# Forming the c12 + c22 operand of the FFN's second stage with an accumulating DMA into DRAM instead of a vector add, and re-deriving hs2

A Trainium2 kernel in raw Bass, reviewed for correctness before it was run.

## The reference

~~~python
import numpy as np
import jax
import jax.numpy as jnp
def _softmax(x, axis=-1):
    return jax.nn.softmax(x, axis=axis)
def _gelu(x):
    return jax.nn.gelu(x, approximate=True)
def _silu(x):
    return jax.nn.silu(x)
def _sigmoid(x):
    return jax.nn.sigmoid(x)
def _layernorm(x, axis=-1, eps=1e-05):
    m = jnp.mean(x, axis=axis, keepdims=True)
    v = jnp.var(x, axis=axis, keepdims=True)
    return (x - m) / jnp.sqrt(v + eps)
def _scatter_add(tgt, idx, src, axis=0):
    return tgt.at[idx].add(src)
def _segment_sum(src, seg, n):
    return jax.ops.segment_sum(src, seg, n)
kernel_name = 'mk_adaln_ffn_d1_seqx_r4_7f282e'
def setup_inputs(seed: int=0):
    np.random.seed(seed)
    _w = jnp.asarray
    def _rec_inputs():
        import jax
        import jax.numpy as jnp
        _rk = jax.random.key(seed)
        x = -7.109e-05 + 0.9999 * jax.random.normal(jax.random.fold_in(_rk, 1), (32, 64, 1024), jnp.float32)
        _lenS = 64 - jax.random.randint(jax.random.fold_in(_rk, 7), (32,), 0, max(1, 64 // 4) + 1, jnp.int32)
        _lenS2 = 64 - jax.random.randint(jax.random.fold_in(_rk, 8), (32,), 0, max(1, 64 // 4) + 1, jnp.int32)
        itok_B_0_15 = jax.random.randint(jax.random.fold_in(_rk, 11), (32,), 0, 16, jnp.int32)
        return (x, itok_B_0_15)
    x, itok_B_0_15 = _rec_inputs()
    def _L0_cond_setup():
        import jax, jax.numpy as jnp
        import numpy as np
        B, C, T = (64, 64, 1024)
        S, D = (16, 64)
        key = jax.random.key(seed)
        k1, k2, k3 = jax.random.split(key, 3)
        x = jax.random.normal(k1, (B, C, T), dtype=jnp.float32)
        condition = jax.random.randint(k2, (B,), 0, S, dtype=jnp.int64)
        bound = float(np.sqrt(6.0 / C))
        weights = jax.random.uniform(k3, (S, C, D), dtype=jnp.float32, minval=-bound, maxval=bound)
        return {'x': x, 'condition': condition, 'weights': weights}
    _L0_cond_all = _L0_cond_setup()
    _L0_cond_in = {k: v for k, v in _L0_cond_all.items() if k in ('weights',)}
    del _L0_cond_all
    def _L0_ffn_setup():
        import jax, jax.numpy as jnp
        import numpy as np
        B, S, D, F = (4, 512, 1024, 4096)
        key = jax.random.key(seed)
        k = jax.random.split(key, 5)
        scale_in = 1.0 / np.sqrt(D)
        scale_out = 1.0 / np.sqrt(F)
        return {'input': jax.random.normal(k[0], (B, S, D), dtype=jnp.float32), 'inter_w': jax.random.normal(k[1], (D, F), dtype=jnp.float32) * scale_in, 'inter_b': jax.random.normal(k[2], (F,), dtype=jnp.float32) * 0.02, 'output_w': jax.random.normal(k[3], (F, D), dtype=jnp.float32) * scale_out, 'output_b': jax.random.normal(k[4], (D,), dtype=jnp.float32) * 0.02}
    _L0_ffn_all = _L0_ffn_setup()
    _L0_ffn_in = {k: v for k, v in _L0_ffn_all.items() if k in ('inter_w', 'inter_b', 'output_w', 'output_b')}
    del _L0_ffn_all
    return {'x': x, 'itok_B_0_15': itok_B_0_15, 'L0_cond_weights': _L0_cond_in['weights'], 'L0_ffn_inter_w': _L0_ffn_in['inter_w'], 'L0_ffn_inter_b': _L0_ffn_in['inter_b'], 'L0_ffn_output_w': _L0_ffn_in['output_w'], 'L0_ffn_output_b': _L0_ffn_in['output_b']}
def reference(x, itok_B_0_15, L0_cond_weights, L0_ffn_inter_w, L0_ffn_inter_b, L0_ffn_output_w, L0_ffn_output_b):
    import jax
    import jax.numpy as jnp
    def _L0_cond_ref(x, condition, weights):
        import jax, jax.numpy as jnp
        import numpy as np
        B, C, T = (64, 64, 1024)
        S, D = (16, 64)
        W = weights[condition]
        return jnp.einsum('bct,bcd->bdt', x, W)
    def _L0_ffn_ref(input, inter_w, inter_b, output_w, output_b):
        import jax, jax.numpy as jnp
        import numpy as np
        B, S, D, F = (4, 512, 1024, 4096)
        h = jax.nn.gelu(jnp.einsum('bsd,df->bsf', input, inter_w) + inter_b, approximate=True)
        out = jnp.einsum('bsf,fd->bsd', h, output_w) + output_b
        return out
    x = x + _L0_ffn_ref(_L0_cond_ref(x, itok_B_0_15, L0_cond_weights), L0_ffn_inter_w, L0_ffn_inter_b, L0_ffn_output_w, L0_ffn_output_b)
    return x
_drawn_inputs = setup_inputs
def setup_inputs(seed=0):
    import zlib
    import numpy as np
    out = dict(_drawn_inputs(seed))
    spreads = {}
    factors = {'L0_ffn_inter_b': 5.585, 'L0_ffn_output_b': 3.976}
    for name, (base, spread) in spreads.items():
        noise = np.random.default_rng([zlib.crc32(name.encode()), seed]).standard_normal(out[name].shape)
        drawn = base * np.exp(spread * noise) if base else spread * noise
        out[name] = jnp.asarray(drawn.astype(out[name].dtype))
    for name, factor in factors.items():
        out[name] = (out[name] * factor).astype(out[name].dtype)
    return out
~~~

## The kernel before

This version passed the check below.

Parts that the change does not touch are left out, as marked.

~~~python
from contextlib import ExitStack
import concourse.bass as bass
from concourse import mybir
F32 = mybir.dt.float32
F32R = mybir.dt.float32r
I32 = mybir.dt.int32
ALU = mybir.AluOpType
ACT = mybir.ActivationFunctionType
P = 128
BANK = 512
KIB = 1024
BASE = 1152
PRODUCTS = 7
FRESH = (0, 1, 5)
ROLE = (0, 1, 0, 1, 0, 1, 0)
def build(nc, x, itok, cond_w, w1, b1, w2, b2, out):
    B, C, D = x.shape
    SETS = cond_w.shape[0]
    F = w1.shape[1]
    PER = P // C
    PASSES = 2
    TILES = B // PER // PASSES
    KB = D // P
    KH = KB // 2
    GROUP = 512
    NG = F // GROUP
    PAIRS = 2 * NG
    CHUNKS = 2 * PRODUCTS
    S1STEPS = NG * CHUNKS
    S2STEPS = PAIRS * PRODUCTS
    STEPS = S1STEPS + S2STEPS
    RING = 3
    LAG = 5
    WARM = 11
    HRING = 4
    TB = 4
# ... lines 37 to 42 left out
    h_mem = nc.dram_tensor("h_mem", [PASSES, PRODUCTS, NG, P, 2 * BANK], F32, kind="Internal").ap()
    y_raw_mem = nc.dram_tensor("y_raw_mem", [KH, P, 4, BANK], F32, kind="Internal").ap()
    y_mem = nc.dram_tensor("y_mem", [PRODUCTS, P, 2, KH, BANK], F32, kind="Internal").ap()
    with ExitStack() as ctx:
        def at(name, kib, shape, dt=F32):
            return nc.alloc_sbuf_tensor_at(name, [P, *shape], dt, offset=BASE + int(kib * KIB))
        def sem(name):
            return ctx.enter_context(nc.semaphore(name))
# ... lines 51 to 59 left out
        b21 = y_whole[5]
        t2_y = t4_y = y_whole[6]
        w1_raw = [at("w1_raw0", 112, [KB, GROUP]), at("w1_raw1", 128, [KB, GROUP])]
        c11, c12, c22, c21 = (at(n, 144 + 4 * i, [2, BANK]) for i, n in enumerate(("c11", "c12", "c22", "c21")))
        acc = at("acc", 128, [TILES, D])
        x1 = [at(f"x1_{j}", k, [D]) for j, k in enumerate((128, 132, 136, 140, 156, 216, 200, 184))]
        lhs = [at(f"lhs{i}", 160 + 4 * i, [2, BANK], F32R) for i in range(RING)]
        rhs = [at(f"rhs{i}", 172 + 4 * i, [2, BANK], F32R) for i in range(RING)]
        s4_w, s1_w, s2_w = (at(n, 172 + 4 * i, [KH, 2 * P]) for i, n in enumerate(("s4_w", "s1_w", "s2_w")))
        x0 = at("x0", 172, [TILES, D])
        y1_stage = [at(f"y1_stage{i}", 188 + 4 * i, [KB, P]) for i in range(2)]
        h_raw = [at(f"h_raw{i}", 184 + 4 * i, [2, BANK]) for i in range(HRING)]
        hs1, hs2, hs3, hs4 = (at(f"hs{i + 1}", 200 + 4 * i, [2, BANK]) for i in range(4))
        y1_in = at("y1_in", 184, [4, BANK])
        y1_out = [at(f"y1_out{i}", 192 + 4 * i, [2, BANK], F32R) for i in range(2)]
        cond_all = at("cond_all", 204, [SETS, C])[0:C]
        wdiag = at("wdiag", 208, [PASSES * TILES, P])
        b2_all = at("b2_all", 216, [D])
        b1_rows = at("b1_rows", 220, [P])
        b1_col = at("b1_col", 220.5, [F // P])
        itok_sb = at("itok_sb", 221, [B], I32)
        ones = at("ones", 96, [2 * P])
        table_ahead = at("table_ahead", 221.25, [8])
        ps = ctx.enter_context(nc.psum_tensor("ps", [P, 8, BANK], F32))
        itok_in = sem("itok_in")
        cond_in = sem("cond_in")
        b1_in = sem("b1_in")
        b2_in = sem("b2_in")
        x0_in = [sem(f"x0_in{j}") for j in range(TILES)]
        x0_half = [sem(f"x0_half{j}") for j in range(2)]
        x1_in = [sem(f"x1_in{j}") for j in range(TILES)]
        x_in = [sem(f"x_in{j}") for j in range(TILES)]
        w1_in = [[sem(f"w1_in{i}{k}") for k in range(2)] for i in range(2)]
        w2_in = {q: [sem(f"w2_in{q}{i}") for i in range(2)] for q in ("11", "12", "22", "21")}
        h_in = [sem(f"h_in{i}") for i in range(HRING)]
        y1_staged = [sem(f"y1_staged{i}") for i in range(2)]
        a11_in = sem("a11_in")
        y1_back = sem("y1_back")
        y1_kept = [sem(f"y1_kept{i}") for i in range(2)]
        y_in = [sem(f"y_in{i}") for i in range(PRODUCTS)]
        c11_kept, c21_kept, c22_kept = sem("c11_kept"), sem("c21_kept"), sem("c22_kept")
        hs_kept = [sem(f"hs_kept{i + 1}") for i in range(4)]
        out_kept = [sem(f"out_kept{i}") for i in range(5)]
        out_done, out_ended = sem("out_done"), sem("out_ended")
        ones_made = sem("ones_made")
        wdiag_zero = sem("wdiag_zero")
        picked = [sem(f"picked_{e}") for e in ("pool", "act", "dve")]
        picked1 = sem("picked1")
        s_made = [sem(f"s_made{i + 1}") for i in range(4)]
        t_made = [sem(f"t_made{i + 1}") for i in range(4)]
        cond_done = sem("cond_done")
        cond1_done = sem("cond1_done")
        step_done = sem("step_done")
        tile_done = sem("tile_done")
        kept_act = sem("kept_act")
        y1_taken = sem("y1_taken")
        y_hi = sem("y_hi")
        lhs_hi = sem("lhs_hi")
        rhs_hi = sem("rhs_hi")
        s1_copied = sem("s1_copied")
        p5_copied = sem("p5_copied")
        s2_copied = sem("s2_copied")
        c11_gelu, c12_gelu, c21_gelu, c22_gelu = (sem(f"{n}_gelu") for n in ("c11", "c12", "c21", "c22"))
        y1_hi = sem("y1_hi")
        b1_ready = sem("b1_ready")
        kept_dve = sem("kept_dve")
        y_t = sem("y_t")
        y_split = sem("y_split")
        lhs_lo = sem("lhs_lo")
        rhs_lo = sem("rhs_lo")
        c11_added, c12_added, c22_added = (sem(f"{n}_added") for n in ("c11", "c12", "c22"))
        hs_made = [sem(f"hs_made{i + 1}") for i in range(4)]
        b2_added = sem("b2_added")
        acc_added = sem("acc_added")
        y1_t = sem("y1_t")
        y1_split = sem("y1_split")
        block = ctx.enter_context(nc.Block())
        def blk(b):
            return slice(b * P, (b + 1) * P)
        def step1(h, g, c):
            return h * STEPS + g * CHUNKS + c
        def step2(h, j, q=0):
            return h * STEPS + S1STEPS + j * PAIRS + q
# ... lines 143 to 154 left out
            return (raw[:, 0:KH, lo], s1_w[:, :, lo], s2_w[:, :, lo], s4_w[:, :, lo],
                    raw[:, 0:KH, hi], raw[:, KH:KB, lo], raw[:, KH:KB, hi])[i]
        def split1(s, part):
            return lhs[s % RING][:, part, :].rearrange("p (k f) -> p k f", k=KH)
        def w2_part(j, q):
            return (W11, W11, W11, W22, W12, W21, W21)[j][:, pair_of(j, q), :]
        def h_part(j, q):
            n = j * NG + q // 2
            return n % HRING, h_raw[n % HRING][:, q % 2, :]
        def y1_item(g, c):
            slot = 6 * (g - 1) + c // 2 - 1
            kb, i = divmod(slot, PRODUCTS + 2)
            return kb * PRODUCTS + i - 2 if 0 < g < NG - 1 and c in range(2, CHUNKS, 2) and i >= 2 else None
        BEHIND = (1, 1, 3, 3, 5, 5, 7, 9)
        def which(engine, i):
            return engine.value_load(itok_sb[0:1, i:i + 1], min_val=0, max_val=SETS - 1)
        def pick(i, number):
            j, s = divmod(i, PER)
            rows = slice(s * C, (s + 1) * C)
            return wdiag[rows, j:j + 1, rows], cond_all[:, bass.ds(number, 1), :]
        QUARTER = ((0, 0), (1, 1), (0, 1), (0, 1), (1, 1), (0, 0), (1, 0))
        ENDS = (slice(0, BANK // 2), slice(BANK // 2, BANK))
        ADDED = (2 * PRODUCTS - 1) * 2
        @block.sync
        def _(sp):
            def load_w1(h, g):
                i = g % 2
                n = h * NG + g
                if n >= 2 and g >= 2:
                    sp.wait_ge(lhs_lo, step1(h, g - 2, CHUNKS))
                for k in range(2):
                    cols = slice(0, GROUP)
                    if n == 0 and k == 0:
                        sp.dma_start(w1_raw[0][:, 0:KH, 0:2 * P], w1_v[:, 0:KH, 0:2 * P]).then_inc(a11_in, 16)
                        cols = slice(2 * P, GROUP)
                    sp.dma_start(w1_raw[i][:, k * KH:(k + 1) * KH, cols],
                                 w1_v[:, k * KH:(k + 1) * KH, g * GROUP + cols.start:g * GROUP + cols.stop]).then_inc(w1_in[i][k], 16)
            def keep(h, product, g, tile, done):
                sp.dma_start(h_mem[h, product, g], tile[:].rearrange("p b t -> p (b t)")).then_inc(done, 16)
            def keep_rest(h, g):
                n = h * NG + g + 1
                sp.wait_ge(hs_made[0], n)
                keep(h, 1, g, hs1, hs_kept[0])
                sp.wait_ge(c11_gelu, 2 * n)
                keep(h, 0, g, c11, c11_kept)
                if g == NG - 1:
                    load_h(h, HRING)
                if (h, g) == (0, 0):
                    for i in range(2):
                        sp.wait_ge(y1_staged[i], 32 * TB)
                    sp.dma_start(y1_in[:], y_raw_mem[0]).then_inc(y1_back, 16)
                sp.wait_ge(hs_made[2], n)
                keep(h, 4, g, hs3, hs_kept[2])
                sp.wait_ge(c21_gelu, 2 * n)
                keep(h, 5, g, c21, c21_kept)
                if g == NG - 1:
                    load_h(h, HRING + 1)
                sp.wait_ge(hs_made[1], n)
                keep(h, 2, g, hs2, hs_kept[1])
                sp.wait_ge(hs_made[3], n)
                keep(h, 3, g, hs4, hs_kept[3])
            def load_h(h, n):
                j, i = divmod(n, NG)
                g = (i + NG // 2) % NG if j == PRODUCTS - 1 else i
                kept = (c11_kept, hs_kept[0], hs_kept[1], hs_kept[3], hs_kept[2], c21_kept, c22_kept)[j]
                sp.wait_ge(kept, 16 * (h * NG + g + 1))
                if n >= HRING:
                    sp.wait_ge(lhs_lo, step2(h, 0, 2 * (n - HRING) + 2))
                elif h > 0:
                    sp.wait_ge(lhs_lo, step2(h - 1, PRODUCTS))
                else:
                    sp.wait_ge(y1_kept[n % 2], 16 * KH * PRODUCTS // 2)
                sp.dma_start(h_raw[n % HRING][:].rearrange("p b t -> p (b t)"), h_mem[h, j, g]).then_inc(h_in[n % HRING], 16)
            def load_w2(q, half):
                k, n = int(q[0]) - 1, int(q[1]) - 1
                tile = {"11": W11, "12": W12, "22": W22, "21": W21}[q]
                for b in range(2):
                    gs = slice(half * NG // 2, (half + 1) * NG // 2)
                    pairs = slice(half * NG + b, (half + 1) * NG, 2)
                    sp.dma_start(tile[:, pairs, :], w2_v[k, b][:, gs, n * BANK:(n + 1) * BANK]).then_inc(w2_in[q][half], 16)
            def keep_y1(item):
                kb, i = divmod(item, PRODUCTS)
                sp.wait_ge(y1_split, item + 1)
                sp.dma_start(y_mem[i][:, :, kb, :], y1_out[item % 2][:].bitcast(F32)).then_inc(y1_kept[item % 2], 16)
# ... lines 239 to 264 left out
                                 y1_stage[j % 2][:, k * KH:(k + 1) * KH, :]).then_inc(y1_staged[j % 2], 16)
                if j == TB:
                    load_w1(0, 1)
            for h in range(PASSES):
                for g in range(NG):
                    if g + 1 < NG and (h, g) != (0, 0):
                        if (h, g) == (1, 0):
                            sp.wait_ge(out_kept[0], 16)
                            sp.wait_ge(out_kept[1], 16)
                        load_w1(h, g + 1)
                    if g > 0:
                        keep_rest(h, g - 1)
                    if (h, g) == (0, 2):
                        sp.dma_start(b2_all[:], b2.partition_broadcast(P)).then_inc(b2_in, 16)
                    if h == 0:
                        for c in range(CHUNKS):
                            if y1_item(g, c) is not None:
                                keep_y1(y1_item(g, c))
                    if g == NG - 1:
                        for n in range(HRING):
                            load_h(h, n)
                        sp.wait_ge(step_done, step1(h, g, 4))
                        for half in range(2):
                            load_w2("11", half)
                        sp.wait_ge(step_done, step1(h, g, 8))
                        for half in range(2):
                            load_w2("12", half)
                    sp.wait_ge(c22_gelu, 2 * (h * NG + g + 1))
                    keep(h, 6, g, c22, c22_kept)
                keep_rest(h, NG - 1)
                for n in range(HRING + 2, PRODUCTS * NG):
                    load_h(h, n)
                    if n == 6:
                        sp.wait_ge(lhs_lo, step1(h, NG - 1, CHUNKS))
                        for j in range(TB):
                            load_x(h, j)
                    if n == 7:
                        sp.wait_ge(c11_kept, 16 * (h + 1) * NG)
                        sp.wait_ge(c21_kept, 16 * (h + 1) * NG)
                        sp.wait_ge(c22_kept, 16 * (h + 1) * NG)
                        sp.wait_ge(hs_made[3], (h + 1) * NG)
                        for j in range(TB, TILES):
                            load_x(h, j)
                    if n == 8:
                        sp.wait_ge(step_done, step1(h, NG - 1, 12))
                        for half in range(2):
                            load_w2("22", half)
                    if n == 12:
                        sp.wait_ge(step_done, step1(h, NG - 1, CHUNKS))
                        for half in range(2):
                            load_w2("21", half)
                    if h == 0:
                        if n == 44:
                            sp.wait_ge(t_made[2], PAIRS)
                            sp.wait_ge(rhs_lo, rhs_n(h, 4))
                            load_y(4)
                            load_y(5)
                        if n == 46:
                            sp.wait_ge(rhs_lo, rhs_n(h, 5))
                            load_y(2)
                            load_y(3)
                        if n == 52:
                            sp.wait_ge(t_made[3], PAIRS)
                            load_y(0)
                            load_y(1)
                    if n == 45:
                        sp.wait_ge(b2_added, (h + 1) * TILES)
                        sp.wait_ge(acc_added, (h * PRODUCTS + 4) * 2)
                        store(h, 3, out_kept[0] if h == 0 else out_done)
                    if n == 47:
                        sp.wait_ge(acc_added, (h * PRODUCTS + 5) * 2)
                        store(h, 4, out_kept[2] if h == 0 else out_done)
                    if n == 54:
                        sp.wait_ge(acc_added, (h * PRODUCTS + 6) * 2)
                        store(h, 5, out_kept[1] if h == 0 else out_done)
                if h == 0:
                    sp.wait_ge(rhs_lo, rhs_n(h, 6, PAIRS // 2))
                    load_w1(1, 0)
                    m, n = QUARTER[6]
                    cols = slice(n * BANK, (n + 1) * BANK)
                    for u in range(2):
                        sp.wait_ge(acc_added, PRODUCTS * 2 - 1 + u)
                        rows = slice(4 * m + 2 * u, 4 * m + 2 * u + 2)
                        sp.dma_start(out_tok[0, :, rows, cols], acc[:, rows, cols]).then_inc(out_kept[3 + u], 16)
                    load_y(6)
            m, n = QUARTER[6]
            for tb in range(TB):
                sp.wait_ge(acc_added, ADDED + 2 + tb)
                cols = slice(n * BANK, (n + 1) * BANK) if tb < TB - 1 else ENDS[0]
                sp.dma_start(out_tok[1, :, 4 * m + tb, cols], acc[:, 4 * m + tb, cols]).then_inc(out_done, 16)
            for i in range(5):
                sp.wait_ge(out_kept[i], 16)
            sp.wait_ge(out_done, 16 * (3 + TB))
            sp.wait_ge(out_ended, 16)
        @block.gpsimd
        def _(pool):
            nc.gpsimd.memset(wdiag[0:C, :, C:P], 0.0).then_inc(wdiag_zero, 1)
            nc.gpsimd.memset(wdiag[C:P, :, 0:C], 0.0).then_inc(wdiag_zero, 1)
            pool.wait_ge(itok_in, 16)
            number = which(pool, 0)
            pool.wait_ge(cond_in, 32)
            for i in range(0, TILES * PER, 3):
                to, of = pick(i, which(pool, i) if i > 0 else number)
                nc.gpsimd.tensor_copy(to, of).then_inc(picked[0], 1)
            pool.wait_ge(picked[0], 6)
            def picks1(first_j, end_j):
                for i in range((TILES + first_j) * PER, (TILES + end_j) * PER):
                    to, of = pick(i, which(pool, i))
                    nc.gpsimd.tensor_copy(to, of).then_inc(picked1, 1)
                pool.wait_ge(picked1, end_j * PER)
            picks1(0, TILES)
            for h in range(PASSES):
                for g in range(NG):
                    n = h * NG + g
                    raw = w1_raw[g % 2]
                    a11, a12 = raw[:, 0:KH, 0:2 * P], raw[:, KH:KB, 0:2 * P]
                    a21, a22 = raw[:, 0:KH, 2 * P:4 * P], raw[:, KH:KB, 2 * P:4 * P]
                    if n == 0:
                        pool.wait_ge(a11_in, 16)
                    for k in range(2):
                        pool.wait_ge(w1_in[g % 2][k], 16 * (n // 2 + 1))
                    if (h, g) == (0, 1):
                        pool.wait_ge(y_split, 2 * PRODUCTS)
                    if g > 0:
                        pool.wait_ge(lhs_lo, step1(h, g - 1, 4))
                    elif h > 0:
                        pool.wait_ge(step_done, step2(h - 1, PRODUCTS, -2))
                    else:
                        pool.wait_ge(cond_done, KB)
                        pool.wait_ge(lhs_lo, 2)
                    nc.gpsimd.tensor_tensor(s1_w[:], a21, a22, ALU.add).then_inc(s_made[0], 1)
                    if g > 0:
                        pool.wait_ge(lhs_lo, step1(h, g - 1, 6))
                    elif h > 0:
                        pool.wait_ge(step_done, step2(h - 1, PRODUCTS, -1))
                    else:
                        pool.wait_ge(lhs_lo, 4)
                    pool.wait_ge(s_made[0], n + 1)
                    nc.gpsimd.tensor_tensor(s2_w[:], s1_w[:], a11, ALU.subtract).then_inc(s_made[1], 1)
                    if g > 0:
                        pool.wait_ge(lhs_lo, step1(h, g - 1, 8))
                    elif h > 0:
                        pool.wait_ge(step_done, step2(h - 1, PRODUCTS))
                    else:
                        pool.wait_ge(lhs_lo, 6)
                    pool.wait_ge(s_made[1], n + 1)
                    nc.gpsimd.tensor_tensor(s4_w[:], a12, s2_w[:], ALU.subtract).then_inc(s_made[3], 1)
                    nc.gpsimd.tensor_tensor(a21, a11, a21, ALU.subtract).then_inc(s_made[2], 1)
        @block.tensor
        def _(pe):
            def cond(n):
                for j in range(n * TB, (n + 1) * TB):
                    pe.wait_ge(x0_half[j] if j < 2 else x0_in[j], 16)
                    for e in range(3):
                        pe.wait_ge(picked[e], len(range(e, PER * (j + 1), 3)))
                    for kb in range(KB):
                        if j < 2 and kb == KH:
                            pe.wait_ge(x0_in[j], 16)
                        if j == TB:
                            pe.wait_ge(kept_dve if kb % 2 else kept_act, kb // 2 + 1)
                        last = nc.tensor.matmul(ps[:, kb, blk(j - n * TB)], x0[:, j, blk(kb)], wdiag[:, j, :],
                                                start=True, stop=True)
                        if j == n * TB + TB - 1:
                            last.then_inc(cond_done, 1)
            def cond1(j):
                pe.wait_ge(x1_in[j], 16)
                pe.wait_ge(picked1, PER * (j + 1))
                if j < 2:
                    pe.wait_ge(kept_act, KB)
                    pe.wait_ge(kept_dve, KB)
                else:
                    pe.wait_ge(y1_taken, 2 * (j - 1))
                for kb in range(KB):
                    last = nc.tensor.matmul(ps[:, 4 + 2 * (j % 2) + kb // KH, blk(kb % KH)], x1[j][:, blk(kb)],
                                            wdiag[:, TILES + j, :], start=True, stop=True)
                    if kb % KH == KH - 1:
                        last.then_inc(cond1_done, 1)
            def first(h, g, c):
                i, p = divmod(c, 2)
                s, n = step1(h, g, c), h * NG + g
                bank = bank1(h, g, ROLE[i], p)
                if i == 0 and g >= 2:
                    pe.wait_ge(c21_gelu, 2 * (n - 2) + p + 1)
                elif i == 0 and h > 0:
                    pe.wait_ge(acc_added, (PRODUCTS if g else PRODUCTS - 1) * 2)
                elif i == 0 and g == 0:
                    pe.wait_ge(kept_dve if p else kept_act, KH + 1)
                elif i == 0:
                    pe.wait_ge(y1_taken, 2 * TILES)
                if i == 1 and h == 0 and g == 0:
# ... lines 455 to 531 left out
        def _(act):
# ... lines 533 to 567 left out
                act.wait_ge(step_done, step1(h, g, c) + 1)
                role = ROLE[c // 2]
                nc.scalar.activation(to[:, p, :], ps[:, bank1(h, g, role, p), :], ACT.Copy).then_inc(copied, 1)
            def gelu(g, m, p, tile, of, made):
                nc.scalar.activation(tile[:, p, :], of, ACT.Gelu_apprx_tanh,
                                     bias=b1_col[:, 4 * g + 2 * m + p:4 * g + 2 * m + p + 1]).then_inc(made, 1)
            def gelu_c11(h, g, p):
                act.wait_ge(c11_added, 2 * (h * NG + g) + p + 1)
                gelu(g, 0, p, c11, c11[:, p, :], c11_gelu)
            def gelu_c21(h, g, p):
                n = h * NG + g
                act.wait_ge(step_done, step1(h, g, 12 + p) + 1)
                if g > 0 and p == 0:
                    act.wait_ge(c21_kept, 16 * n)
                    act.wait_ge(hs_made[3], n)
                gelu(g, 1, p, c21, ps[:, bank1(h, g, 0, p), :], c21_gelu)
            def trail(h, g, c):
                if c == 0:
                    gelu_c11(h, g, 0)
                if c == 1:
                    gelu_c11(h, g, 1)
                    gelu_c21(h, g, 0)
                if c == 2:
                    gelu_c21(h, g, 1)
            def within(h, g, c):
                n = h * NG + g
                if (h, g, c) == (0, 0, 10):
                    act.wait_ge(b1_ready, P // 32)
                if c in (4, 5):
                    p = c - 4
                    if g > 0 and p == 0:
                        act.wait_ge(c11_kept, 16 * n)
                        act.wait_ge(hs_made[1], n)
                    if (h, g, p) == (1, 0, 0):
                        act.wait_ge(out_kept[2], 16)
                        act.wait_ge(out_kept[3], 16)
                    copy1(h, g, p, p, c11, s1_copied)
                if c in (6, 7):
                    p = c - 6
                    if g > 0 and p == 0:
                        act.wait_ge(c22_kept, 16 * n)
                    if (h, g, p) == (1, 0, 0):
                        act.wait_ge(out_kept[4], 16)
                    copy1(h, g, 2 + p, p, c22, p5_copied)
                if c in (8, 9):
                    copy1(h, g, c - 4, c - 8, c12, s2_copied)
                if c in (10, 11):
                    p = c - 10
                    act.wait_ge(c12_added, 2 * n + p + 1)
                    gelu(g, 0, p, c12, c12[:, p, :], c12_gelu)
                if c in (12, 13):
                    p = c - 12
                    act.wait_ge(c22_added, 2 * n + p + 1)
                    gelu(g, 1, p, c22, c22[:, p, :], c22_gelu)
            def high2(h, j, q):
                s, r = step2(h, j, q), (j * PAIRS + q) % RING
                pair = pair_of(j, q)
                half = pair * 2 // PAIRS
                slot, of = h_part(j, q)
                act.wait_ge(step_done, s - RING + 1)
                act.wait_ge(h_in[slot], 16 * ((h * PRODUCTS * NG + j * NG + q // 2) // HRING + 1))
                nc.scalar.activation(lhs[s % RING][:, 0, :], of, ACT.Copy).then_inc(lhs_hi, 1)
                if j == 0:
                    act.wait_ge(w2_in["11"][half], 32 * (h + 1))
                elif j == 3:
                    act.wait_ge(w2_in["22"][half], 32 * (h + 1))
                elif j == 5:
                    act.wait_ge(w2_in["21"][half], 32 * (h + 1))
                else:
                    act.wait_ge(t_made[{1: 0, 2: 1, 4: 2, 6: 3}[j]], h * PAIRS + pair + 1)
                nc.scalar.activation(rhs[r][:, 0, :], w2_part(j, q), ACT.Copy).then_inc(rhs_hi, 1)
            def y1_high(kb, i):
                item = kb * PRODUCTS + i
                if i == 0:
                    act.wait_ge(y1_back, 16 * (kb + 1))
                if i in (1, 2, 4, 6):
                    act.wait_ge(y1_t, 4 * kb + {1: 1, 2: 2, 4: 3, 6: 4}[i])
                if item >= 2:
                    act.wait_ge(y1_kept[item % 2], 16 * (item // 2))
                nc.scalar.activation(y1_out[item % 2][:, 0, :], y1_in[:, (0, 0, 0, 3, 1, 2, 2)[i], :], ACT.Copy).then_inc(y1_hi, 1)
            act.dma_start(cond_all[:, SETS // 2:SETS], cond_sets[:, SETS // 2:SETS]).then_inc(cond_in, 16)
            act.dma_start(itok_sb[0:1], itok.rearrange("(o b) -> o b", o=1)).then_inc(itok_in, 16)
            act.dma_start(b1_rows[0:F // P], b1.rearrange("(a p) -> a p", p=P)).then_inc(b1_in, 16)
            act.wait_ge(ones_made, 1)
            nc.scalar.activation(table_ahead[:, 0:1], ones[:, 0:1], ACT.Gelu_apprx_tanh)
            act.wait_ge(itok_in, 16)
            number = which(act, 1)
# ... lines 655 to 685 left out
                        high2(h, j, q)
                        if j == 0:
                            trail(h, NG - 1, q)
            act.wait_ge(acc_added, ADDED + TB + 2)
            act.dma_start(out_tok[1, :, TILES - 1, ENDS[1]], acc[:, TILES - 1, ENDS[1]]).then_inc(out_ended, 16)
        @block.vector
        def _(dve):
            def y_keep(n):
                for kb in range(1, KB, 2):
                    dve.wait_ge(cond_done, n * KB + kb + 1)
                    to = ((b11, b12), (b21, b22))[kb // KH][n]
                    nc.vector.tensor_copy(to[:, kb % KH, :], ps[:, kb, :]).then_inc(kept_dve, 1)
            def y_low(i):
                whole = (b11, t1_y, t2_y, b22, t3_y, b21, t4_y)[i]
                for u in range(2):
                    dve.wait_ge(y_hi, 2 * i + u + 1)
                    half = slice(2 * u, 2 * u + 2)
                    nc.vector.tensor_tensor(y[i][:, 1, half, :], whole[:, half, :], y[i][:, 0, half, :].bitcast(F32),
                                            ALU.subtract).then_inc(y_split, 1)
            def y_sum(to, a, b):
                for u in range(2):
                    half = slice(2 * u, 2 * u + 2)
                    nc.vector.tensor_tensor(to[:, half], a[:, half], b[:, half], ALU.subtract).then_inc(y_t, 1)
            def low1(h, g, c):
                s = step1(h, g, c)
                dve.wait_ge(lhs_hi, s + 1)
                nc.vector.tensor_tensor(split1(s, 1), w1_part(h, g, c), split1(s, 0).bitcast(F32),
                                        ALU.subtract).then_inc(lhs_lo, 1)
            def add1(h, g, c, p, tile, added):
                dve.wait_ge(step_done, step1(h, g, c) + 1)
                bank = bank1(h, g, ROLE[c // 2], p)
                nc.vector.tensor_tensor(tile[:, p, :], ps[:, bank, :], tile[:, p, :], ALU.add).then_inc(added, 1)
            def add_c11(h, g, p):
                dve.wait_ge(s1_copied, 2 * (h * NG + g) + p + 1)
                add1(h, g, 10 + p, p, c11, c11_added)
            def combine(to, a, b, op, made):
                nc.vector.tensor_tensor(to[:], a[:], b[:], op).then_inc(made, 1)
            def trail(h, g, c):
                n = h * NG + g + 1
                if c == 0:
                    add_c11(h, g, 1)
                    dve.wait_ge(c12_gelu, 2 * n)
                    dve.wait_ge(c22_gelu, 2 * n)
                    if n > 1:
                        dve.wait_ge(hs_kept[0], 16 * (n - 1))
                    combine(hs1, c12, c22, ALU.add, hs_made[0])
                if c == 2:
                    dve.wait_ge(c11_gelu, 2 * n)
                    if n > 1:
                        dve.wait_ge(hs_kept[2], 16 * (n - 1))
                    combine(hs3, c11, c12, ALU.subtract, hs_made[2])
                if c == 3:
                    dve.wait_ge(hs_made[0], n)
                    if n > 1:
                        dve.wait_ge(hs_kept[1], 16 * (n - 1))
                    combine(hs2, hs1, c11, ALU.subtract, hs_made[1])
                if c == 4:
                    dve.wait_ge(c21_gelu, 2 * n)
                    dve.wait_ge(hs_made[1], n)
                    if n > 1:
                        dve.wait_ge(hs_kept[3], 16 * (n - 1))
                    combine(hs4, c21, hs2, ALU.subtract, hs_made[3])
            def within(h, g, c):
                n = h * NG + g
                if c in (9, 10):
                    p = c - 9
                    dve.wait_ge(s2_copied, 2 * n + p + 1)
                    add1(h, g, 6 + p, p, c12, c12_added)
                if c in (11, 12):
                    p = c - 11
                    dve.wait_ge(p5_copied, 2 * n + p + 1)
                    add1(h, g, 8 + p, p, c22, c22_added)
                if c == 13:
                    add_c11(h, g, 0)
            def low2(h, j, q):
                s, r = step2(h, j, q), (j * PAIRS + q) % RING
                slot, of = h_part(j, q)
                dve.wait_ge(lhs_hi, s + 1)
                nc.vector.tensor_tensor(lhs[s % RING][:, 1, :], of, lhs[s % RING][:, 0, :].bitcast(F32),
                                        ALU.subtract).then_inc(lhs_lo, 1)
                dve.wait_ge(rhs_hi, rhs_n(h, j, q) + 1)
                nc.vector.tensor_tensor(rhs[r][:, 1, :], w2_part(j, q), rhs[r][:, 0, :].bitcast(F32),
                                        ALU.subtract).then_inc(rhs_lo, 1)
            def add2(h, j, u, tiles):
                m, n = QUARTER[j]
                if step2(h, j, PAIRS) == PASSES * STEPS:
                    dve.wait_ge(tile_done, (u + 1) * tiles)
                else:
                    dve.wait_ge(step_done, step2(h, j, PAIRS))
                if j < 2 and u == 0:
                    for i in range(TILES):
                        dve.wait_ge(x_in[i], 16 * (h + 1))
                rows = slice(4 * m + u * tiles, 4 * m + (u + 1) * tiles)
                banks = slice(bank2(h, j, u * tiles), bank2(h, j, u * tiles) + tiles)
                cols = slice(n * BANK, (n + 1) * BANK)
                nc.vector.tensor_tensor(acc[:, rows, cols], ps[:, banks, :], acc[:, rows, cols],
                                        ALU.add).then_inc(acc_added, 1)
            def add_b2(h, j):
                nc.vector.tensor_tensor(acc[:, j, :], acc[:, j, :], b2_all[:], ALU.add).then_inc(b2_added, 1)
            def combine_w2(h, n, pair):
                if n == 0:
# ... lines 787 to 789 left out
                to, a, b = ((W11, W12, W11), (W11, W22, W11), (W12, W22, W12), (W21, W21, W11))[n]
                nc.vector.tensor_tensor(to[:, pair], a[:, pair], b[:, pair], ALU.subtract).then_inc(t_made[n], 1)
            def y1_sum(kb, n):
                to, a, b = ((0, 1, 0), (0, 3, 0), (1, 3, 1), (2, 2, 0))[n]
                if n == 0:
                    dve.wait_ge(y1_back, 16 * (kb + 1))
                if n in (1, 3):
                    dve.wait_ge(y1_t, 4 * kb + (1 if n == 1 else 3))
                nc.vector.tensor_tensor(y1_in[:, to, :], y1_in[:, a, :], y1_in[:, b, :], ALU.subtract).then_inc(y1_t, 1)
            def y1_low(kb, i):
                item = kb * PRODUCTS + i
                dve.wait_ge(y1_hi, item + 1)
                o = y1_out[item % 2]
                nc.vector.tensor_tensor(o[:, 1, :], y1_in[:, (0, 0, 0, 3, 1, 2, 2)[i], :], o[:, 0, :].bitcast(F32),
                                        ALU.subtract).then_inc(y1_split, 1)
            nc.vector.memset(ones[:], 1.0).then_inc(ones_made, 1)
            dve.wait_ge(itok_in, 16)
# ... lines 807 to 871 left out
            nc.vector.tensor_tensor(last_tile[:, ENDS[1]], ps[:, bank2(1, 6, TB - 1), ENDS[1]], last_tile[:, ENDS[1]],
                                    ALU.add).then_inc(acc_added, 1)
            for tb in range(TB - 1):
                add2(1, 6, tb, 1)
            for e, cols in enumerate(ENDS):
                dve.wait_ge(tile_done, TB + e)
                nc.vector.tensor_tensor(last_tile[:, cols], ps[:, bank2(1, 6 - e, TB - 1), cols], last_tile[:, cols],
                                        ALU.add).then_inc(acc_added, 1)
_INS = ["x", "itok_B_0_15", "L0_cond_weights", "L0_ffn_inter_w", "L0_ffn_inter_b", "L0_ffn_output_w", "L0_ffn_output_b"]
def kernel(**inputs):
# ... lines 882 to 887 left out
    for name in _INS:
        a = _np.ascontiguousarray(inputs[name])
        arrays[f"in_{name}_dram"] = a
        args.append(nc.dram_tensor(f"in_{name}_dram", a.shape, _mybir.dt.from_np(a.dtype), kind="ExternalInput").ap())
    out = nc.dram_tensor("out_dram", arrays["in_x_dram"].shape, F32, kind="ExternalOutput").ap()
# ... lines 893 to 896 left out
~~~

## The change

The sum c12 + c22, one of the seven left operands of the second stage, is no longer built on the vector engine in `hs1`. SP stores c12 into `h_mem[h, 1, g]`, and the Pool queue then adds c22 onto it with an accumulating DMA. `hs2` is formed as c22 - hs3, which equals c22 - c11 + c12, so it no longer needs the sum in SBUF. This takes one [128, 1024] vector operation out of every group, with new waits protecting c12 and c22 while the DMAs read them.

~~~diff
--- before.py
+++ after.py
@@ -97,8 +97,9 @@
         y1_back = sem("y1_back")
         y1_kept = [sem(f"y1_kept{i}") for i in range(2)]
         y_in = [sem(f"y_in{i}") for i in range(PRODUCTS)]
         c11_kept, c21_kept, c22_kept = sem("c11_kept"), sem("c21_kept"), sem("c22_kept")
+        c12_kept = sem("c12_kept")
         hs_kept = [sem(f"hs_kept{i + 1}") for i in range(4)]
         out_kept = [sem(f"out_kept{i}") for i in range(5)]
         out_done, out_ended = sem("out_done"), sem("out_ended")
         ones_made = sem("ones_made")
@@ -192,10 +193,10 @@
             def keep(h, product, g, tile, done):
                 sp.dma_start(h_mem[h, product, g], tile[:].rearrange("p b t -> p (b t)")).then_inc(done, 16)
             def keep_rest(h, g):
                 n = h * NG + g + 1
-                sp.wait_ge(hs_made[0], n)
-                keep(h, 1, g, hs1, hs_kept[0])
+                sp.wait_ge(c12_gelu, 2 * n)
+                keep(h, 1, g, c12, c12_kept)
                 sp.wait_ge(c11_gelu, 2 * n)
                 keep(h, 0, g, c11, c11_kept)
                 if g == NG - 1:
                     load_h(h, HRING)
@@ -302,8 +303,10 @@
                         sp.wait_ge(c11_kept, 16 * (h + 1) * NG)
                         sp.wait_ge(c21_kept, 16 * (h + 1) * NG)
                         sp.wait_ge(c22_kept, 16 * (h + 1) * NG)
                         sp.wait_ge(hs_made[3], (h + 1) * NG)
+                        sp.wait_ge(c12_kept, 16 * (h + 1) * NG)
+                        sp.wait_ge(hs_kept[0], 16 * (h + 1) * NG)
                         for j in range(TB, TILES):
                             load_x(h, j)
                     if n == 8:
                         sp.wait_ge(step_done, step1(h, NG - 1, 12))
@@ -371,8 +374,13 @@
                 for i in range((TILES + first_j) * PER, (TILES + end_j) * PER):
                     to, of = pick(i, which(pool, i))
                     nc.gpsimd.tensor_copy(to, of).then_inc(picked1, 1)
                 pool.wait_ge(picked1, end_j * PER)
+            def add_c22(h, g):
+                n = h * NG + g + 1
+                pool.wait_ge(c22_gelu, 2 * n)
+                pool.wait_ge(c12_kept, 16 * n)
+                pool.dma_start(h_mem[h, 1, g], c22[:].rearrange("p b t -> p (b t)"), accum_op=ALU.add).then_inc(hs_kept[0], 16)
             picks1(0, TILES)
             for h in range(PASSES):
                 for g in range(NG):
                     n = h * NG + g
@@ -409,8 +417,11 @@
                         pool.wait_ge(lhs_lo, 6)
                     pool.wait_ge(s_made[1], n + 1)
                     nc.gpsimd.tensor_tensor(s4_w[:], a12, s2_w[:], ALU.subtract).then_inc(s_made[3], 1)
                     nc.gpsimd.tensor_tensor(a21, a11, a21, ALU.subtract).then_inc(s_made[2], 1)
+                    if g > 0:
+                        add_c22(h, g - 1)
+                add_c22(h, NG - 1)
         @block.tensor
         def _(pe):
             def cond(n):
                 for j in range(n * TB, (n + 1) * TB):
@@ -605,12 +616,17 @@
                 if c in (6, 7):
                     p = c - 6
                     if g > 0 and p == 0:
                         act.wait_ge(c22_kept, 16 * n)
+                        act.wait_ge(hs_kept[0], 16 * n)
+                        act.wait_ge(hs_made[1], n)
                     if (h, g, p) == (1, 0, 0):
                         act.wait_ge(out_kept[4], 16)
                     copy1(h, g, 2 + p, p, c22, p5_copied)
                 if c in (8, 9):
+                    if n > 0 and c == 8:
+                        act.wait_ge(c12_kept, 16 * n)
+                        act.wait_ge(hs_made[2], n)
                     copy1(h, g, c - 4, c - 8, c12, s2_copied)
                 if c in (10, 11):
                     p = c - 10
                     act.wait_ge(c12_added, 2 * n + p + 1)
@@ -723,23 +739,20 @@
             def trail(h, g, c):
                 n = h * NG + g + 1
                 if c == 0:
                     add_c11(h, g, 1)
-                    dve.wait_ge(c12_gelu, 2 * n)
-                    dve.wait_ge(c22_gelu, 2 * n)
-                    if n > 1:
-                        dve.wait_ge(hs_kept[0], 16 * (n - 1))
-                    combine(hs1, c12, c22, ALU.add, hs_made[0])
                 if c == 2:
                     dve.wait_ge(c11_gelu, 2 * n)
+                    dve.wait_ge(c12_gelu, 2 * n)
                     if n > 1:
                         dve.wait_ge(hs_kept[2], 16 * (n - 1))
                     combine(hs3, c11, c12, ALU.subtract, hs_made[2])
                 if c == 3:
-                    dve.wait_ge(hs_made[0], n)
+                    dve.wait_ge(hs_made[2], n)
+                    dve.wait_ge(c22_gelu, 2 * n)
                     if n > 1:
                         dve.wait_ge(hs_kept[1], 16 * (n - 1))
-                    combine(hs2, hs1, c11, ALU.subtract, hs_made[1])
+                    combine(hs2, c22, hs3, ALU.subtract, hs_made[1])
                 if c == 4:
                     dve.wait_ge(c21_gelu, 2 * n)
                     dve.wait_ge(hs_made[1], n)
                     if n > 1:
~~~

## The check

The check is the build for the chip, then a run in the instruction-level simulator with its race detector on. The run must end, and the outputs must be finite and agree with the reference within bounds. The ways it can end:

A. it passes
B. a data race: two accesses to the same memory (SBUF, PSUM or DRAM) that nothing orders, a PSUM bank conflict among them
C. a semaphore race: a wait that different increments can meet, or an increment or clear that is not ordered with a wait and can change what the wait sees
D. deadlock or hang: instructions wait on each other for ever, whether the build finds the cycle, the simulator stops, or the run times out
E. NaN or inf turns up in an output or on the way
F. wrong values: finite, but they differ from the reference by more than the check allows
G. a read of memory that was never written or still holds another tile's data, or an access out of bounds
H. the build refuses the kernel: no space, an operand or instruction that the hardware rules do not allow, or a check of the builder such as low-precision accumulation
I. the chip stops the program with an error

## The review, before the run

**DRAM slot `h_mem[h, 1, g]`.** There are two writers and one reader.
- SP writes c12 after `sp.wait_ge(c12_gelu, 2 * n)`.
- Pool accumulates only after `pool.wait_ge(c12_kept, 16 * n)`, the full completion count. The accumulate's read of its destination therefore cannot meet the first write or unwritten bytes.
- `load_h` for j = 1 waits on `hs_kept[0]`, which only the accumulating DMA now increments. It cannot see c12 alone.

**c22 reuse.** The readers are the product-6 store, the accumulating DMA and DVE's `hs2`.
- For g > 0, the copy at c = 6 waits on `c22_kept`, `hs_kept[0]` and `hs_made[1]`, which covers all three.
- At (1, 0) that block is skipped. SP has by then waited for `hs_kept[0]` at 128, `c22_kept` at 128 and `hs_made[3]` at 8 before loading x over the region. The chain `x_in`, `acc_added`, `out_kept` then reaches ACT.

**c12 reuse.** The readers are the SP store and `hs3`. ACT waits on `c12_kept` and `hs_made[2]` at c = 8 for every n > 0, (1, 0) included. `acc` rows 4 to 7 overlay c11 to c21. The new waits on `c12_kept` and `hs_kept[0]` before `load_x(h, j)` cover the DMAs.

**c11 and hs3.** c11 is guarded by `hs_made[1]`. `hs2` no longer reads c11, but DVE waits on `hs_made[2]` before it, so `hs_made[1]` still implies that `hs3` has read c11. `hs2` reads `hs3` after that wait. The next `hs3` write follows the `hs4` wait on `hs_made[1]` and the wait on `hs_kept[2]`.

**Counts.** Both `c12_kept` and `hs_kept[0]` rise by 16 for each group, to 256 over 16 groups. The next DMA on either is issued only after ACT has waited for the previous one, or, for `hs_kept[0]` at the pass boundary, after SP has. No threshold can be met by a mix of two DMAs. `hs_made[0]` is never incremented now, and both visible waits on it are gone. The omitted regions are not touched by the change and would have to hide another.

**Deadlock.** ACT at (h, g, 6) needs `add_c22(h, g - 1)`.
- Pool reaches it after its four sums for g. These need w1 of g, `lhs_lo` up to (h, g - 1, 8) and, at (0, 1), `y_split` at 14, all earlier than ACT's position.
- Pool also needs the c12 store, which is the first item of `keep_rest`. In front of it are `load_w1`'s wait for the end of g - 1 and the previous group's y1 and c22 stores.
- None of these needs ACT past c = 6 of g. At a pass end, `add_c22(h, NG - 1)` stands before Pool's pass-1 waits, and SP's wait at n = 7 comes after `keep_rest`. No cycle.

**Numerics.** c22 - (c11 - c12) equals the old value up to fp32 rounding, and the sum in DRAM is the same fp32 add. Source and destination are both [128, 1024] F32, so there is no cast.

**Engine rule.** The Trainium skill's page on DMA (Bandwidth & Descriptors) ties accumulation to the GpSimd queue, which is the one used.

**Least trust: the Pool DMA itself.** It is the only Pool DMA in the visible code. The skill's SBUF page gives the software descriptor rings a 16 KiB carveout. This layout ends at 1152 + 221.25 × 1024 + 32 = 227744 of 229376 bytes, so a default carveout cannot fit. `BASE = 1152` suggests a shrunken one below it, set in code not shown. By the DMA page's layout, a plain 128-row transfer, without the accumulate, needs about 9 descriptors per engine and side. At 16 bytes each that fits in 1 KiB, and only one such DMA is in flight at a time. A stricter builder check remains possible.

Chances: A 72%, B 7%, C 3%, D 5%, E 1%, F 2%, G 2%, H 6%, I 2%.

Forecast: A

## The result

The version passed the check. It also gave the right result on a Trainium2 chip.

## An earlier try

An earlier version of this change failed with a data race:

~~~text
RaceCondition: Single-core race (core 0)
WRITE(acc_71) without proper synchronization with prior op READ(c22_69) that updates hs_kept1 to 128, but this WRITE only waited on hs_kept1 >= 112. Both are SDMA packets (numbered per (queue, engine) ring, over the whole run, in the order their producers registered them): prior is packets on SWDGE queue 0 (qPoolDynamic) engines 0,1,2,3,4,5,6,7,8,9,10,11,12,13,14,15 (#7 on engine 0); current is packets on HWDGE queue of SP (qSPDynamicHW) engines 0,1,2,3,4,5,6,7,8,9,10,11,12,13,14,15 (#163 on engine 0): different DMA queues, and nothing but a waited semaphore orders packets across queues. Remed [cut]
Prior Instruction I-1413 :  PL DMACopy wait:S[c12_kept]>=128 out=[dt.float32@h_mem_set+1966080:[[1024, 128], [1, 1024]]] in=[dt.float32@c22_69_set:[[1024, 128], [1, 1024]]] queue=qPoolDynamic mode=Copy oob_is_err=True cce_op=AluOpType.add single_packet=False ant_dge_precooked=False  update:S[hs_kept1]+=16
[cut]
~~~

From that version to this one:

~~~diff
--- before.py
+++ after.py
@@ -298,18 +298,20 @@
                     if n == 6:
                         sp.wait_ge(lhs_lo, step1(h, NG - 1, CHUNKS))
                         for j in range(TB):
                             load_x(h, j)
                     if n == 7:
                         sp.wait_ge(c11_kept, 16 * (h + 1) * NG)
                         sp.wait_ge(c21_kept, 16 * (h + 1) * NG)
                         sp.wait_ge(c22_kept, 16 * (h + 1) * NG)
                         sp.wait_ge(hs_made[3], (h + 1) * NG)
+                        sp.wait_ge(c12_kept, 16 * (h + 1) * NG)
+                        sp.wait_ge(hs_kept[0], 16 * (h + 1) * NG)
                         for j in range(TB, TILES):
                             load_x(h, j)
                     if n == 8:
                         sp.wait_ge(step_done, step1(h, NG - 1, 12))
                         for half in range(2):
                             load_w2("22", half)
                     if n == 12:
                         sp.wait_ge(step_done, step1(h, NG - 1, CHUNKS))
                         for half in range(2):
~~~

## Which parts matter

Each of these was run through the same check:

- the change without its part at lines 196 to 306 (from `sp.wait_ge(hs_made[0], n)`) of the kernel before: deadlocked ("DeadlockException: Deadlock detected! / simulate(): machine quiescent with 13 timeline(s) still parked — deadlock: /   core 0 I-10889: parked on SemWait { wait: SyncWait { sync_type: semaphore, id: 195, ant_name: Some("lhs_hi"), wait_mode: sem_ge_imm, wait_value: Some(20), wait_reg: None }, receive_overhead_ns: 7 }")
- the change without its part at lines 727 to 741 (from `dve.wait_ge(c12_gelu, 2 * n)`) of the kernel before: passed the check

## Why

The change gives c12 and c22 new DMA readers, and it makes two queues write one DRAM slot. Each place holds because a wait covers the exact transfer.

**`h_mem[h, 1, g]`.** SP stores c12 after `sp.wait_ge(c12_gelu, 2 * n)`. Pool accumulates only after `pool.wait_ge(c12_kept, 16 * n)`. The load waits on `hs_kept[0]`, which now only the accumulating DMA raises. A load tied to `c12_kept` could have fetched c12 without c22 (not run).

**acc over c12 and c22.** `acc` starts at 128 KiB with 4 KiB rows, so row 5 lies on c12 (148) and row 6 on c22 (152). The earlier try settles this place. It raced between `WRITE(acc_71)` on the SP queue and Pool's `READ(c22_69)`.

The DRAM offset 1966080, divided by the 131072 elements of one slot, is 15 = 1 * 8 + 7. That is pass 0, product 1, group 7, and its completion takes the semaphore to 16 * 8 = 128.

SP's older waits there did not name this DMA. `c22_kept` counts only the product-6 store, and `hs_made[3]` counts vector work. The 112 in the message fits ACT's wait at group 7, 16 * 7, which SP inherits, for instance through `hs_made[3]`.

The diff to the present version adds `sp.wait_ge(hs_kept[0], 16 * (h + 1) * NG)` and its `c12_kept` partner, and the result passed. By the code the `c12_kept` wait looks implied, because Pool waited on it before the accumulate was issued. Dropping it alone was not run.

**c22 and c12 between groups.** ACT's copy into c22 waits on `c22_kept`, `hs_kept[0]` and `hs_made[1]`: the two DMAs and the vector reader. Its copy into c12 waits on `c12_kept` and `hs_made[2]`. Omitting these waits was not run. At (1, 0) the c22 block is skipped, and the x-load waits above, followed by `out_kept`, stand in for it.

**The SP store.** Leaving out the part at lines 196 to 306 restores `sp.wait_ge(hs_made[0], n)`, while DVE no longer increments that semaphore.
- In code order, SP in group 1 calls `keep_rest(0, 0)`. That wait comes first, and the c11 store stands behind it.
- ACT at (0, 1, 4) waits for `c11_kept`, which that store would raise. Its later high-part copies come after.
- So SP waits for an increment that does not exist, and ACT waits for SP.

The parked wait shown, `lhs_hi` at 20, fits DVE's `low1` at step 19 = 14 + 5, that is (0, 1, 5). The visible waits on `lhs_hi` are DVE's. The loop that orders ACT's calls is left out, so ACT's exact parking place is inferred. This run also dropped the store that raises `c12_kept`, so Pool's wait for it in `add_c22` could not be met either. It dropped the x-load waits too, but the hang comes in pass 0, group 1, before they matter.

**hs2.** c22 - (c11 - c12) equals (c12 + c22) - c11 up to rounding. Leaving out the DVE part passed as well: `hs1` is then still computed and `hs2` is taken from it, while DRAM gets its sum from the two DMAs. So the new formula is not needed to pass the check. It is what lets the vector add go. When it is used, `dve.wait_ge(hs_made[2], n)` orders the read of `hs3`.

The evidence does not settle whether every ACT wait is needed, nor what the change does to run time.

## On a chip

This version also gave the right result on a Trainium2 chip. The place to look at on a chip is the accumulating DMA, which by the Trainium skill's page "DMA: Bandwidth & Descriptors" reads its destination and writes it later with nothing holding the bytes between. The code answers this with `pool.wait_ge(c12_kept, 16 * n)`, the first DMA's full count.

## The review in hindsight

The forecast of A was right. The deciding step was to list every reader of c12 and c22, DMAs included, and find a wait for each, ending with "The new waits on `c12_kept` and `hs_kept[0]` before `load_x(h, j)` cover the DMAs." The earlier try confirms that this place needed one: without the pair, the x load raced with Pool's read of c22.

The deadlock trace also held. The remark that `hs_made[0]` is never incremented now, with both visible waits gone, fits the run without the SP part: it puts one of those waits back, and the kernel hangs.

One weakness is the emphasis. "Least trust: the Pool DMA itself" went to the descriptor carveout, which caused no trouble. For the x load over c22 the review gave 128 for `hs_kept[0]`, but did not say how far the other waits reach. Setting that 128 against ACT's 112 would have shown that the `hs_kept[0]` wait carries that place.

## What to carry to other kernels

A counter of another DMA from the same tile, on another queue and not issued behind a wait for this one, does not cover it, and a wait inherited through another engine may stop one transfer short, as 112 did against 128. When an operation is removed, find every wait on the semaphore it raised, and check what other order that wait carried before replacing or removing it. An accumulating DMA must wait for the full completion count of the DMA that wrote its destination, or for something that implies it, and no other DMA in flight may be able to fill that count.
